# A change to a kernel

A Trainium2 kernel in raw Bass. Each change is traced through the code before it is run; then its result is given, and at the end why.

## The inputs

From the reference program:

~~~python
kernel_name = 'mk_gnn_resnorm_d4_gnn_r16_df1ee5'
~~~

The reference program's inputs, by name, type and shape:

~~~text
x: float32 [6250, 128]
src: int32 [106250]
dst: int32 [106250]
edge_attr_128: float32 [106250, 128]
edge_attr_3: float32 [106250, 3]
L0_gnn_W: float32 [128, 128]
L0_gnn_attn_l: float32 [128]
L0_gnn_attn_r: float32 [128]
L1_gnn_global_feat: float32 [1, 128]
L1_gnn_W_c: float32 [384, 128]
L1_gnn_b_c: float32 [128]
L1_gnn_W1: float32 [128, 128]
L1_gnn_b1: float32 [128]
L1_gnn_W2: float32 [128, 128]
L1_gnn_b2: float32 [128]
L1_gnn_W3: float32 [128, 128]
L1_gnn_b3: float32 [128]
L2_gnn_W1: float32 [128, 128]
L2_gnn_as1: float32 [128]
L2_gnn_ad1: float32 [128]
L2_gnn_We1: float32 [3, 128]
L2_gnn_ae1: float32 [128]
L2_gnn_b1: float32 [128]
L2_gnn_g1: float32 [128]
L2_gnn_be1: float32 [128]
L2_gnn_W2: float32 [128, 128]
L2_gnn_as2: float32 [128]
L2_gnn_ad2: float32 [128]
L2_gnn_We2: float32 [3, 128]
L2_gnn_ae2: float32 [128]
L2_gnn_b2: float32 [128]
L2_gnn_g2: float32 [128]
L2_gnn_be2: float32 [128]
L2_gnn_W3: float32 [128, 128]
L2_gnn_as3: float32 [128]
L2_gnn_ad3: float32 [128]
L2_gnn_We3: float32 [3, 128]
L2_gnn_ae3: float32 [128]
L2_gnn_b3: float32 [128]
L2_gnn_g3: float32 [128]
L2_gnn_be3: float32 [128]
L3_gnn_W1: float32 [5, 128, 128]
L3_gnn_b1: float32 [5, 128]
L3_gnn_W2: float32 [5, 128, 128]
L3_gnn_b2: float32 [5, 128]
L3_gnn_bn1_g: float32 [5, 128]
L3_gnn_bn1_b: float32 [5, 128]
L3_gnn_bn2_g: float32 [5, 128]
L3_gnn_bn2_b: float32 [5, 128]
L3_gnn_bn3_g: float32 [5, 128]
L3_gnn_bn3_b: float32 [5, 128]
~~~

## The kernel

This version passes the check below. Parts that the changes do not touch are left out, as marked.

~~~python
from contextlib import ExitStack
import concourse.bass as bass
from concourse import mybir
F32 = mybir.dt.float32
BF16 = mybir.dt.bfloat16
F16 = mybir.dt.float16
F32R = mybir.dt.float32r
I32 = mybir.dt.int32
ALU = mybir.AluOpType
ACT = mybir.ActivationFunctionType
AX = mybir.AxisListType
P = 128
N = 6250
E = 106250
D = 128
NB = -(-N // P)
GB = 5
NBP = -(-NB // (2 * GB)) * 2 * GB
NP = NBP * P
W = 4
TE = W * P
T = -(-E // TE)
TP = T + 1
U = 16
NG = 8
RT = 16
TG = 1
NTG = RT // TG
TITER = T // RT
assert T % RT == 0
K = -(-(T + NB - 1) // U) * U
KJ = -(-K // P)
KP = KJ * P
KW = KP * W
KS = KP + 2 * U
KT = K + U + 8
AHEAD = 3
# ... lines 38 to 43 stand in the diff
RUN = 16
NV = -(-(W * T) // RUN)
NH = 3
PAIR = 2
C = D + 4
DEN, FS, MAX, ER = 0, 1, D + 1, D + 2
R = D + 1
RC = D + 2
CH = 400
NCH = NP // CH
MASKED = 1.0e30
EMPTY = 5.0e29
EPS = 1e-5
GIN = 5
L1U = 8
ET = W * T
DUMP = NB * P
BINS = NB + 1
HT = ET // 2
ABOVE = 2.0 ** 18
PIECE = 11
assert BINS <= 64 and ET * P < ABOVE
RG = 4
LATE = 12
NT = 5
WD = 504
NWIN = -(-(NB * P) // WD)
NKEY = NB * NWIN
AT = -(-E // P)
SU = 16
STREAMS = 2
PASSES = 3
AK = STREAMS * PASSES * K
assert AK >= AT + NKEY - 1
AJ = -(-AK // P)
assert AJ * P == AK
PER = STREAMS * K
DROP = NB * P * NWIN
assert NV * RUN == ET and NV % 2 == 0
DW = 6
DC = 4 * WD
GS = 4
GROUPS = -(-NB // GS)
XE = 3
X0 = 2 * GROUPS - 2
assert X0 + -(-NB // XE) + 2 < NB
PAD_DST = NBP * P
L2VECS = ("b", "g", "be")
GVECS = ("b1", "b2", "bn1_g", "bn1_b", "bn2_g", "bn2_b", "bn3_g", "bn3_b")
def build(nc, a, out):
    ctx = ExitStack()
    with ctx:
        pe, dve, act, pool, sp = nc.tensor, nc.vector, nc.scalar, nc.gpsimd, nc.sync
        def sb(name, cols, dt=F32, parts=P):
            return ctx.enter_context(nc.sbuf_tensor(name, [parts, cols], dt))
        def dram(name, shape, dt=F32):
            return nc.dram_tensor(name, shape, dt).ap()
        src_pad = dram("src_pad", (TP, TE), I32)
# ... lines 102 to 107 stand in the diff
        sums_t = dram("sums_t", (P, NP))
        by_src = dram("by_src", (ET * P, RC))
        counts = dram("counts", ((NB + 1) * P * NWIN, WD), F16)
        adj = counts.rearrange("(i p w) c -> i p (w c)", p=P, w=NWIN)
        of_steps = dram("of_steps", (2, P, AK))
        step_rows = dram("step_rows", (2, AK), I32)
        joint = dram("joint", (1, 1))
        joint_at = dram("joint_at", (1, 1), I32)
        sorted_ids = dram("sorted_ids", (ET, 2 * P))
        X = sb("x_nodes", NBP * D)
        XTa = sb("xT_a", NP)
        XTb = sb("xT_b", NP)
        ident = sb("ident", P)
        ident_b = sb("ident_b", P, BF16)
        ones = sb("ones", P)
        iota_p = sb("iota_p", 1)
        iota_row = sb("iota_row", P)
        Wst = sb("w_static", 8 * D)
        vec = sb("vectors", 128)
        aff = sb("affine", 2)
        base_col = sb("bin_start", 1)
        stat = sb("stats", 6 * 4 * (NBP // (2 * GB)))
        small = sb("small", 64)
        aloop = sb("aloop", 3)
        rows5 = [sb(f"rows5_{h}", GB * D) for h in range(2)]
        Wcur = sb("w_cur", D + 2)
        cur = sb("cur", 4)
        step_col = sb("step_col", KJ)
        run_dst = sb("run_dst", 1)
        er0 = sb("er_0", NBP)
        step_idx = sb("step_idx", KJ, I32)
        gat_only = ctx.enter_context(ExitStack())
        def gsb(name, cols, dt=F32, parts=P):
            return gat_only.enter_context(nc.sbuf_tensor(name, [parts, cols], dt))
        S = gsb("state", NBP * C)
        dve_tab = gsb("dve_table", 3 * KT, I32, 1)
        act_tab = gsb("act_table", 2 * KT, I32, 1)
        pe_tab = gsb("pe_table", KT, I32, 1)
        freetab = gsb("free_table", T // TG, I32, 1)
        fresh = gsb("new_block", KP)
        src_cols = gsb("src_cols", ET)
        dst_cols = gsb("dst_cols", ET)
        Wext = gsb("w_ext", 4 * (D + 2))
        src_idx = gsb("src_idx", ET, I32)
        extra = gsb("extra_counts", NV * NBP, F16)
        staging = gsb("gat_stage", 2 * GB * RC)
# ... lines 154 to 165 stand in the diff
        um = [XTa[:, (8 + i) * MC:(9 + i) * MC] for i in range(4)]
        pt = [XTb[:, i * MC:(i + 1) * MC] for i in range(8)]
        pw = [XTb[:, 8 * MC + i * TE:8 * MC + (i + 1) * TE] for i in range(4)]
        PS = ctx.enter_context(nc.psum_tensor("ps", [P, 8 * 512], F32))
        src_steps, dst_steps = src_cols[:, 0:PER + STREAMS], dst_cols[:, 0:PER + STREAMS]
        window_ids = src_cols[:, PER:PER + WD // 2].bitcast(mybir.dt.int16)
        evicted = [al_cols[:, i * WD // 2:(i + 1) * WD // 2].bitcast(F16) for i in range(2 * STREAMS)]
        node1 = [Wst[:, i * P:(i + 1) * P].bitcast(BF16) for i in range(4)]
        carry = Wst[:, 4 * P:5 * P].bitcast(F16)
        node2 = [staging[:, i * WD // 2:(i + 1) * WD // 2].bitcast(BF16) for i in range(2 * STREAMS)]
        keep_tab, at_tab = (rows5[i][0:1, :].bitcast(I32) for i in range(2))
        assert 2 * STREAMS * WD // 2 <= KW and PER + 2 * U <= GB * D and PER + WD // 2 <= ET
        pos = S[:, 0:ET].bitcast(I32)
        node_ids = XTb[:, NP - 3328:NP].bitcast(mybir.dt.int16)
        def bank(i, cols=512):
            return PS[:, i * 512:i * 512 + cols]
        sems = {}
        for name in ("chain", "load", "load2", "store", "stage", "mm", "evac", "out",
                     "s_ready", "bcast", "old_max", "masked", "weights", "transposed",
                     "pw_ready", "product", "summed", "leaky", "act_a", "act_b", "m_ready",
                     *[f"rows{g}" for g in range(NTG)], *[f"got{g}" for g in range(NTG)], "tiles",
                     *[f"dl{g}" for g in range(NG)], "fetched", "stats", "added", "eq", "eq2", "ranked", "open", "memset", "room",
                     *[f"ld{h}" for h in range(NT)], *[f"st{h}" for h in range(RG)],
                     *[f"kept{h}" for h in range(NH)]):
            sems[name] = ctx.enter_context(nc.semaphore(name))
        sem_list = list(sems.values())
        q = sems
        sem_range = range(min(s.num for s in sem_list), max(s.num for s in sem_list) + 1)
        assert len(sem_range) == len(sem_list)
        def end_phase(pool_dmas=()):
            for name, count in pool_dmas:
                pool.wait_ge(q[name], count)
            if pool_dmas:
                pool.dma_reset(sem_range)
            nc.all_engine_barrier(sems_to_clear=sem_range)
        def settled(eng):
            eng.sem_inc(q["open"], 1)
        class Serial:
            def __init__(self):
# ... lines 205 to 235 left out
        s(pool, lambda: pool.affine_select(out=ident[:, :], in_=ident[:, :], compare_op=ALU.not_equal,
                                           fill=1.0, base=0, pattern=[[-1, P]], channel_multiplier=1))
        s(pool, lambda: pool.iota(iota_p[:, :], pattern=[[0, 1]], base=0, channel_multiplier=1,
# ... lines 239 to 248 left out
        pad_i = XTb[0:1, 0:TE * TP - E].bitcast(I32)
        dump_i = XTb[0:1, 2048:2048 + TE * TP - E].bitcast(I32)
# ... lines 251 to 265 left out
        n_pad = 3 * (TE * TP - E)
        load(row(flat(ea3_pad)[3 * E:]), XTa[0:1, 0:n_pad])
        tail0 = (ET // L1U - 1) * L1U * P
        load(tail_rows[0:E - tail0, :], a["edge_attr_128"][tail0:E, :])
        left = L1U * P - (E - tail0)
# ... lines 271 to 304 left out
        with nc.allow_non_contiguous_dma(reason="vectors laid along partitions"):
            for i, (dst, src) in enumerate(loads):
                (sp, act)[i % 2].dma_start(dst, src).then_inc(q["load"], 16)
            run_i = XTb[0:NV, 2047:2048].bitcast(I32)
            sp.dma_start(run_i, col(a["dst"][0:E:RUN * P])).then_inc(q["load"], 16)
            firsts = XTb[0:1, 1024:1024 + T].bitcast(I32)
            sp.dma_start(firsts, row(a["dst"][0:1 + (T - 1) * TE:TE])).then_inc(q["load"], 16)
# ... lines 312 to 331 left out
        BC, SLOT, NEED = range(3)
# ... lines 333 to 335 left out
        change = XTb[0:1, 3072:3072 + KP]
# ... lines 337 to 343 left out
        s(dve, lambda: dve.tensor_copy(run_dst[0:NV, :], run_i))
# ... lines 345 to 361 left out
        def by_tile(j, to, pad):
            n = min(P, T - j * P)
            return sp, lambda: sp.dma_start(to[0:n, j * TE:(j + 1) * TE], pad[j * P:j * P + n, :]), 16
        s.together(*[by_step(j, *x) for j in range(KJ) for x in ((dstR, dst_pad, TE), (eaR, ea3_pad, 3 * TE))],
# ... lines 366 to 369 left out
        s.together(*[(dve, lambda j=j, v=dlocR[:, j * TE:(j + 1) * TE]: dve.tensor_scalar(
            v, v, b128[:, j:j + 1], None, ALU.subtract)) for j in range(KJ)])
        s(dve, lambda: dve.tensor_copy(dlocB, dlocR))
        s.together((sp, lambda: sp.dma_start(dloc_rows[0:KP, :].rearrange("(j p) e -> p j e", p=P),
                                             dlocB.rearrange("p (j e) -> p j e", e=TE)), 16),
                   (sp, lambda: sp.dma_start(dloc_rows[KP:KP + NG, :], dlocB[0:NG, 0:TE]), 16))
# ... lines 376 to 382 left out
        s(dve, lambda: dve.tensor_copy(src_cols[:, :], alR[:, 0:ET]))
        s(dve, lambda: dve.tensor_copy(src_idx[:, :], alR[:, 0:ET]))
        s(dve, lambda: dve.tensor_copy(dlocR, dstT))
        to_cols(dlocR, alR)
        s(dve, lambda: dve.tensor_copy(dst_cols[:, :], alR[:, 0:ET]))
        again = XTa[:, 0:ET - RUN]
        s(dve, lambda: dve.tensor_tensor(again, alR[:, RUN:ET], alR[:, 0:ET - RUN], ALU.is_equal))
        s(dve, lambda: dve.scalar_tensor_tensor(dst_cols[:, RUN:], again, 0.25, dst_cols[:, RUN:], ALU.mult, ALU.add))
# ... lines 391 to 398 left out
        steptab = XTb[0:1, 0:3 * KP].bitcast(I32)
        s.together(*[(sp, lambda r=r, o=r * KP: sp.dma_start(
            steptab[:, o:o + KP].rearrange("a (j p) -> a j p", p=P),
            rows5[0][r * KJ:(r + 1) * KJ, 0:P].bitcast(I32)), 16) for r in range(3)])
        rowtab = lambda r, o, n=K: steptab[:, r * KP + o:r * KP + o + n]
# ... lines 404 to 414 left out
        s(dve, lambda: dve.tensor_scalar(change, change, MASKED / C, None, ALU.mult))
        s(pe, lambda: pe.matmul(PS[:, 0:KP], ones[0:1, :], change, start=True, stop=True))
        s(dve, lambda: dve.tensor_copy(fresh[:, :], PS[:, 0:KP]))
# ... lines 418 to 421 left out
        for l in range(3):
            w0 = VB[f"We{l}0"]
            s(pe, lambda: pe.matmul(PS[:, 3 * l:3 * l + 3], vcol(f"ae{l}").to_broadcast([P, P]),
# ... lines 425 to 445 left out
        def positions():
            size = HT
            hits = [XTa[:, i * size:(i + 1) * size] for i in range(15)] + \
                [XTb[:, i * size:(i + 1) * size] for i in range(15)] + \
                [ring[:, i * size:(i + 1) * size] for i in range(20)]
            hit = [v.bitcast(BF16) for v in hits]
            assert len(hit) >= BINS
# ... lines 453 to 457 left out
            count, cum = S[:, ET:2 * ET], S[:, 5 * KW:5 * KW + ET]
            whole = count.bitcast(I32)
            pieces = S[:, 5 * KW + ET:5 * KW + ET + HT].bitcast(F16)
            best = S[:, 0:ET]
# ... lines 462 to 482 left out
            def matrices():
                s.together((dve, lambda: dve.tensor_scalar(lower, iota_row[:, :], iota_p[:, :], None, ALU.is_gt)),
                           (dve, lambda: dve.tensor_scalar(below[:, 0:64], iota_row[:, 0:64], iota_p[:, :], None, ALU.is_gt)),
                           (dve, lambda: dve.tensor_scalar(below[:, 64:P], iota_row[:, 0:64], iota_p[:, :], None, ALU.is_gt)),
# ... lines 487 to 490 left out
            def bin_starts():
# ... lines 492 to 494 left out
                s(pe, lambda: pe.matmul(PS[:, 1024:1025], below[0:64, :], cum[0:64, ET - 1:ET], start=True, stop=True))
# ... lines 496 to 503 left out
            def rank_bins():
                s.wait(pe)
                for b in range(BINS):
                    if b >= 4:
                        pe.wait_ge(q["summed"], b - 3)
                    for h in range(2):
                        to = PS[:, b % 4 * 1024 + h * 512:b % 4 * 1024 + h * 512 + HT]
                        pe.matmul(to, earlier, hit[b][:, h * HT:(h + 1) * HT], start=True, stop=False)
                        m = pe.matmul(to, choose[:, b:b + 1].to_broadcast([P, P]), pieces[:, h * HT:(h + 1) * HT],
# ... lines 513 to 535 left out
                s(dve, lambda: dve.tensor_copy(dst.rearrange("p (j k w) -> p j w k", j=KJ, w=W),
                                               PS[:, 2048:2048 + KW].rearrange("p (j w k) -> p j w k", j=KJ, w=W)))
            for l in range(3):
                for c in range(3):
                    v = eaR.rearrange("p (n c) -> p n c", c=3)[:, :, c]
                    w = vl[:, 3 * l + c:3 * l + c + 1]
                    if c == 0:
                        s(dve, lambda: dve.tensor_scalar(alR, v, w, None, ALU.mult))
                    else:
                        s(dve, lambda: dve.scalar_tensor_tensor(alR, v, w, alR, ALU.mult, ALU.add))
                to_cols(alR, al_cols[:, (l + 1) * KW:(l + 2) * KW])
            s(dve, lambda: dve.memset(al_cols[:, 0:KW], 0.0))
        def extra_counts(s):
            at, block = XTa[:, 3072:3072 + ET], XTa[:, 3072 + ET:3072 + 2 * ET]
            whole = XTa[:, 3072 + 2 * ET:3072 + 3 * ET].bitcast(I32)
            room = 3072 + 2 * ET
            size = P + NBP
            one = [XTa[:, room + i * size // 2:room + (i + 1) * size // 2].bitcast(BF16) for i in range(8)]
            off = [XTa[:, room + 4 * size + i * size:room + 4 * size + (i + 1) * size] for i in range(2)]
            whole = XTa[:, 3072 + 2 * ET:3072 + 3 * ET].bitcast(I32)
            s(dve, lambda: dve.tensor_copy(whole, src_cols[:, :]))
            s(dve, lambda: dve.tensor_scalar(whole, whole, 7, None, ALU.logical_shift_right))
            s(dve, lambda: dve.tensor_copy(block, whole))
            s(dve, lambda: dve.scalar_tensor_tensor(at, block, -float(P), src_cols[:, :], ALU.mult, ALU.add))
            s(dve, lambda: dve.tensor_scalar(block, block, 1.0, None, ALU.add))
            s(dve, lambda: dve.tensor_copy(whole, dst_cols[:, :]))
            same = XTa[:, 3072 + 3 * ET:3072 + 4 * ET]
            s(dve, lambda: dve.tensor_copy(same, whole))
            s(dve, lambda: dve.tensor_tensor(same, dst_cols[:, :], same, ALU.is_gt))
            s(dve, lambda: dve.tensor_tensor(block, block, same, ALU.mult))
            s(dve, lambda: dve.tensor_scalar(block, block, -1.0, 1.0, ALU.mult, ALU.add))
            s(dve, lambda: dve.tensor_scalar(at, at, -1.0, None, ALU.mult))
            def make(v):
                if v == 0:
                    s.wait(act)
                if v >= 8:
                    act.wait_ge(q["product"], v - 7)
                act.activation(off[v % 2][:, 0:P], iota_row[:, :], ACT.Abs, bias=at[:, v:v + 1])
                act.activation(off[v % 2][:, P:size], iota_row[:, 0:NBP], ACT.Abs, bias=block[:, v:v + 1]
                               ).then_inc(q["act_a"], 1)
# ... lines 576 to 581 stand in the diff
            for v in range(ET):
                r = v // RUN
                if v % RUN == 0 and r >= 4:
                    pe.wait_ge(q["evac"], r - 3)
                pe.wait_ge(q["eq"], v + 1)
# ... lines 587 to 592 stand in the diff
            n = ET // L1U
            rows_of = a["edge_attr_128"]
            tiled = lambda v: v.rearrange("(t p) f -> p t f", p=P)
            s = Serial()
            number_nodes(s)
            for g in range(n):
                b = g % RG
                if g == RG:
                    edge_scores(s)
                    source_steps(s)
                    make = extra_counts(s)
                src = rows_of[g * L1U * P:(g + 1) * L1U * P, :] if g < n - 1 else tail_rows
                for eng in (sp, act):
# ... lines 606 to 611 stand in the diff
                    for v in range((g - LATE) * ET // (n - LATE), (g - LATE + 1) * ET // (n - LATE)):
                        make(v)
                pool.wait_ge(q[f"ld{b}"], 16 * (g // RG + 1))
                pool.wait_ge(q["stage"], 2 * (g + 1))
                settled(pool)
                for u in range(L1U):
                    pool.indirect_dma_start(by_src[:, :],
# ... lines 619 to 624 stand in the diff
                m = min(512, n - o)
                s(pe, lambda: pe.matmul(PS[:, o:o + m], ones[0:1, :], row[:, o:o + m], start=True, stop=True))
            count_below(s, n, ids, out)
        def count_below(s, n, ids, out):
            for j in range(out.shape[1]):
                s(dve, lambda: dve.tensor_scalar(XTa[:, 0:n], PS[:, 0:n], ids[:, j:j + 1], 0.0, ALU.is_le, ALU.add,
                                                 accum_out=out[:, j:j + 1]))
        def to_rows(s, cols, n, kj, tabs, dt=I32):
            s(pe, lambda: pe.transpose(PS[0:n * kj, 1024:1024 + P], cols, ident[:, :]))
            s(dve, lambda: dve.tensor_copy(rows5[0][0:n * kj, 0:P].bitcast(dt), PS[0:n * kj, 1024:1024 + P]))
            s.together(*[(sp, lambda r=r: sp.dma_start(tabs[r].rearrange("a (j p) -> a j p", p=P),
                                                       rows5[0][r * kj:(r + 1) * kj, 0:P].bitcast(dt)), 16)
                         for r in range(n)])
        def mod(s, out, src, tmp, k, factor):
            s(dve, lambda: dve.tensor_copy(tmp, src))
            s(dve, lambda: dve.tensor_scalar(tmp, tmp, k - 1, None, ALU.bitwise_and))
            s(dve, lambda: dve.tensor_copy(out, tmp))
            s(dve, lambda: dve.tensor_scalar(out, out, float(factor), None, ALU.mult))
        def number_nodes(s):
            rows = [(XTa if o < 3 else XTb)[:, o % 3 * 1664:(o % 3 + 1) * 1664] for o in range(4)]
            s.together((pool, lambda: pool.iota(step_col[:, :], pattern=[[P, KJ]], base=0, channel_multiplier=1,
                                                allow_small_or_imprecise_dtypes=True)),
                       *[(pool, lambda o=o, v=v: pool.iota(v, pattern=[[1, 1664]], base=o * 1664, channel_multiplier=0,
                                                           allow_small_or_imprecise_dtypes=True))
                         for o, v in enumerate(rows)])
            s.together(*[(dve, lambda o=o, v=v: dve.tensor_copy(node_ids[:, o * 1664:(o + 1) * 1664], v))
                         for o, v in enumerate(rows)])
        def source_steps(s):
            kc, tc, bc = step_col[:, :], XTb[:, 8:8 + KJ], XTb[:, 16:16 + KJ]
            ti = XTb[:, 32:32 + KJ].bitcast(I32)
            tabR = XTb[:, 64:64 + 5 * KJ]
            r = lambda i: tabR[:, i * KJ:(i + 1) * KJ]
            starts, ends = XTb[:, 128:128 + T], XTb[:, 1024:1024 + T]
            s(dve, lambda: dve.tensor_copy(starts, node_ids[:, 0:T]))
            s(dve, lambda: dve.tensor_scalar(ends, starts, float(TE), base_col[:, :], ALU.mult, ALU.is_ge))
            s(pe, lambda: pe.matmul(PS[:, 0:T], ones[0:NB + 1, :], ends[0:NB + 1, :], start=True, stop=True))
            s(dve, lambda: dve.tensor_scalar(ends, PS[:, 0:T], 1.0, float(NB - 1), ALU.subtract, ALU.min))
            s(dve, lambda: dve.memset(ends[:, 0:1], 0.0))
            s(dve, lambda: dve.tensor_tensor(starts, starts, ends, ALU.add))
# ... lines 664 to 676 left out
            to_rows(s, tabR, 5, KJ, [XTa[0:1, i * KS + U:i * KS + U + KP].bitcast(I32) for i in range(5)])
# ... lines 678 to 685 left out
            s(dve, lambda: dve.tensor_copy(XTa[0:1, o + RG:o + T // RG].bitcast(I32),
                                           starts[0:1, RG:T - 3 * RG:RG]))
        def adjacency_steps():
# ... lines 689 to 756 left out
            for c, cols in enumerate((src_cols, dst_cols)):
                s.together(*[(pe, lambda g=g, n=min(P, ET - g * P): pe.transpose(
                    PS[0:n, g * P:(g + 1) * P], cols[:, g * P:g * P + n], ident[:, :])) for g in range(full + 1)])
                s.together((dve, lambda: dve.tensor_copy(ids[:, 0:full, c * P:(c + 1) * P],
                                                         PS[:, 0:full * P].rearrange("p (g c) -> p g c", c=P))),
                           (dve, lambda: dve.tensor_copy(ids[0:ET - full * P, full, c * P:(c + 1) * P],
                                                         PS[0:ET - full * P, full * P:(full + 1) * P])))
            s.together((sp, lambda: sp.dma_start(sorted_ids[0:full * P, :].rearrange("(g p) c -> p g c", p=P),
                                                 ids[:, 0:full, :]), 16),
                       (sp, lambda: sp.dma_start(sorted_ids[full * P:ET, :], ids[0:ET - full * P, full, :]), 16))
# ... lines 767 to 770 left out
            for c in range(2):
                v = of_step[:, :, c * P:(c + 1) * P]
                s(dve, lambda: dve.tensor_tensor(
                    v, v, r(c).rearrange("p (j a) -> p j a", a=1).to_broadcast([P, AJ, P]), ALU.subtract))
# ... lines 775 to 813 left out
        def feature_to_node(src, t, c, func, scale, shift):
            pe.sem_inc(q["mm"], 2 * GB)
            dve.sem_inc(q["evac"], 2)
            with act.Fori(0, HALF) as it:
                for h in range(2):
                    act.wait_ge(q["mm"], it * (2 * GB) + (h + 1) * GB)
                    act.activation(rows5[h][:, :], src[:, bass.ds((it * 2 + h) * (GB * P), GB * P)],
                                   func, bias=shift, scale=scale).then_inc(q["stage"], 1)
# ... lines 822 to 829 left out
        def linear(src, w, dst, bias, func=None, scale=None, shift=None, second=None, norm=None):
            if func is not None:
                with act.Fori(0, NCH // 2) as it:
                    for h in range(2):
                        act.wait_ge(q["mm"], it * 2 + h + 1)
                        act.activation(rows5[h][:, 0:CH], src[:, bass.ds((it * 2 + h) * CH, CH)], func,
                                       bias=shift, scale=scale).then_inc(q["stage"], 1)
# ... lines 837 to 871 left out
        def stats_of(src, i, size, n, done, count):
            dve.wait_ge(q[done], count)
            settled(dve)
            dve.bn_stats(stat[:, bass.ds(i * 6, 6)], src[:, bass.ds(i * size, n)]).then_inc(q["stats"], 1)
# ... lines 876 to 887 left out
        def relu_norm(src, gamma, beta):
            width_of = lambda w: min(WD, NB * P - w * WD)
            for w in range(NWIN):
                v = src[:, w * WD:w * WD + width_of(w)]
                act.activation(v, v, ACT.Relu, bias=aff[:, 1:2], scale=aff[:, 0:1]).then_inc(q["stage"], 1)
# ... lines 893 to 896 left out
        def conv_out(bias, gamma, beta):
# ... lines 898 to 905 left out
            def stage(it, h):
                dve.wait_ge(q["mm"], it * (2 * GB) + (h + 1) * GB)
                settled(dve)
                dve.tensor_tensor(rows5[h][:, :].rearrange("p (b c) -> p b c", c=D), group_src(S, C)(it * 2 + h),
                                  w[:, bass.ds((it * 2 + h) * GB, GB)].rearrange("p (b a) -> p b a", a=1)
                                  .to_broadcast([P, GB, D]), ALU.mult).then_inc(q["stage"], 1)
# ... lines 912 to 936 left out
        def layer_norm():
            st = XTa[:, 0:6 * NBP]
            v = st.rearrange("p (b c) -> p b c", c=6)
# ... lines 940 to 946 left out
            def stats(g):
                for i in range(LU):
                    dve.bn_stats(st[:, 6 * i:][:, bass.ds(g * (6 * LU), 6)], X[:, i * D:][:, bass.ds(g * (LU * D), D)]
# ... lines 950 to 973 left out
            with act.Fori(0, own // LU) as g:
                for i in range(LU):
                    act.activation(at(X, i, g, D), at(X, i, g, D), ACT.Identity, bias=at(shift, i, g, 1),
                                   scale=at(rstd, i, g, 1))
# ... lines 978 to 982 left out
        def project(keep):
# ... lines 984 to 989 left out
            for h in range(2):
                sp.sem_inc(q[f"st{h}"], 16)
            def stage(g, h):
                act.wait_ge(q["mm"], g + 1)
                act.activation(rows5[h][:, :], XTa[:, bass.ds(g * (GB * P), GB * P)],
                               ACT.Identity, bias=aff[:, 1:2], scale=aff[:, 0:1]).then_inc(q["stage"], 1)
            def rows_out(it, h):
                act.wait_ge(q["mm"], it * 2 + h + 3)
                act.wait_ge(q[f"st{h}"], it * 16 + 16)
# ... lines 999 to 1022 left out
            with dve.Fori(0, HALF) as it:
                for h in range(2):
                    dve.wait_ge(q["out"], (it * 2 + h) * 2 + 6)
                    for b0, n in ((0, 3), (3, GB - 3)):
                        o = h * 1024 + b0 // 3 * 512
                        v = PS[:, o:o + n * W2].rearrange("p (b c) -> p b c", c=W2)
                        st = S[:, bass.ds((it * 2 + h) * (GB * C) + b0 * C, n * C)] \
                            .rearrange("p (b c) -> p b c", c=C)
                        if keep:
                            dve.tensor_copy(st[:, :, FS:FS + D], v[:, :, 0:D])
                            dve.tensor_scalar(st[:, :, MAX:MAX + 1], v[:, :, D:D + 1], cur[:, 3:4], None, ALU.add)
                            to = st[:, :, ER:ER + 1]
# ... lines 1035 to 1038 left out
            with sp.Fori(0, HALF) as it:
                for h in range(2):
                    sp.wait_ge(q["out"], (it * 2 + h) * 2 + 6)
                    sp.dma_start(gat_rows[bass.ds((it * 2 + h) * (GB * P), GB * P), :]
                                 .rearrange("(b p) f -> p b f", p=P),
                                 gst[h].rearrange("p (b c) -> p b c", c=RC)).then_inc(q[f"st{h}"], 16)
            for h in range(2):
                sp.wait_ge(q[f"st{h}"], 16 * HALF + 16)
# ... lines 1047 to 1088 left out
        def keep_pair(eng, begin, n):
            h = n % NH
            eng.wait_ge(q[f"rows{h}"], 16 * PAIR * W * (n // NH + 1))
            eng.dma_start(gathered[begin // PAIR + n, :, :], held[h]).then_inc(q[f"kept{h}"], 16)
# ... lines 1093 to 1096 left out
        def gather_first_layer(begin, end):
            first, pairs = begin // PAIR, (end - begin) // PAIR
            assert begin % PAIR == 0 and end % PAIR == 0
            each = PAIR * W
            for n in range(pairs):
                h = n % NH
                if n >= NH:
                    pool.wait_ge(q[f"kept{h}"], 16 * (n // NH))
                for u in range(each):
                    i = first_tile(first + n) * W + u
                    pool.indirect_dma_start(held[h][:, u * RC:(u + 1) * RC], None, gat_rows[:, :],
                                            bass.IndirectOffsetOnAxis(src_idx[:, i:i + 1], 0)
                                            ).then_inc(q[f"rows{h}"], 16)
            return [(f"kept{h}", 16 * ((pairs + NH - 1 - h) // NH)) for h in range(NH)]
        def stream_first_layer():
            direct = [g for g in range(RT) if not is_stored(g)]
            assert RT % (2 * PAIR) == 0 and SOON <= RT
# ... lines 1114 to 1159 left out
        NODE, COL, BLOCK = range(3, 6)
        LIMIT = {BC: (0, NB * C), SLOT: (0, (RT - 1) * W * RC), NEED: (1, T), NODE: (0, NB * P), COL: (0, ET - W),
# ... lines 1162 to 1186 left out
        def gat_edges(al0, streamed=False, turn=None):
# ... lines 1188 to 1195 left out
            node_row = window_ids[:, 0:P].rearrange("p (a n) -> p a n", a=1).to_broadcast([P, STREAMS, P])
# ... lines 1197 to 1213 left out
            def make_nodes(n, u, have):
                if have(2):
                    dve.wait_ge(q["added"], n * STREAMS - STREAMS)
                dve.tensor_tensor(node1[u % 4].rearrange("p (x n) -> p x n", n=P), node_row,
                                  src_steps[:, u * STREAMS:][:, bass.ds((n - u) * STREAMS, STREAMS)]
                                  .rearrange("p (x a) -> p x a", a=1).to_broadcast([P, STREAMS, P]), ALU.is_equal)
# ... lines 1220 to 1235 left out
            def evict_counts(n, u, have):
                for x in range(STREAMS):
                    act.wait_ge(q["added"], n * STREAMS + x + 1)
                    if have(2):
                        act.wait_ge(q[f"st{u % 2 * STREAMS + x}"], (n - u) * 8 + u // 2 * 16)
                    act.activation(evicted[u % 2 * STREAMS + x], tile(x), ACT.Copy).then_inc(q["out"], 1)
            def store_counts(n, u, later):
                for x in range(STREAMS):
                    act.wait_ge(q["out"], n * STREAMS + x + 1)
                    act.dma_start(counts[bass.ds(store_at[later % 2 * STREAMS + x], P, step=NWIN), :],
                                  evicted[u % 2 * STREAMS + x]).then_inc(q[f"st{u % 2 * STREAMS + x}"], 16)
            def pe_body(n, u, have, look):
                if have(0):
                    pe.wait_ge(q["s_ready"], n + 1)
                    if have(wide_scores):
                        pe.wait_ge(q["masked"], n + 1 - wide_scores)
                    for w in range(W):
                        m = pe.transpose(spread(u)[:, w * P:(w + 1) * P],
                                         s_col[u % 4][:, w:w + 1].to_broadcast([P, P]), ident[:, :])
                    m.then_inc(q["bcast"], 1)
                if have(7):
                    v = (u - 7) % U
                    pe.wait_ge(q["pw_ready"], n - 6)
                    if have(9):
                        pe.wait_ge(q["summed"], n - 8)
                    for w in range(W):
                        m = pe.matmul(bank(BO + v % 2, R), pw[v % 4][:, w * P:(w + 1) * P],
                                      ring[:, w * RC:][:, bass.ds(look(SLOT, -PE_LAG), R)], start=w == 0, stop=w == W - 1)
                    m.then_inc(q["product"], 1)
                if have(5):
                    v = (u - 5) % U
                    pe.wait_ge(q["weights"], n - 4)
                    for w in range(W):
                        m = pe.transpose(bank(BP + v % 2)[:, w * P:(w + 1) * P], pt[v % 8][:, w * P:(w + 1) * P],
                                         ident[:, :])
                    m.then_inc(q["transposed"], 1)
                if have(0) and not streamed:
                    add_counts(n, u, have)
            def scores(n, u, slot):
                dve.wait_ge(q["fetched"], n + 1)
                el = ring[:, RC - 1:][:, bass.ds(slot, W, step=RC)]
                dve.tensor_tensor(s_col[u % 4][:, :], el, al_cols[:, u * W:][:, bass.ds((n - u) * W + al0, W)], ALU.add
                                  ).then_inc(q["s_ready"], 1)
            def next_max(n, u, look):
                dve.scalar_tensor_tensor(sm[(u + 1) % 8][:, TE + 1:TE + 2], sm[u % 8][:, TE:TE + 1],
# ... lines 1281 to 1300 stand in the diff
                    v = (u - 8) % U
                    st = S[:, bass.ds(look(BC, -DVE_LAG), R)]
                    dve.wait_ge(q["product"], n - 7)
                    if have(9):
                        dve.wait_ge(q["summed"], n - 8)
                    dve.scalar_tensor_tensor(st, st, pt[v % 8][:, TE + 1:TE + 2], bank(BO + v % 2, R),
                                             ALU.mult, ALU.add).then_inc(q["summed"], 1)
                if have(1):
                    w = um[(u - 1) % 4]
                    dve.wait_ge(q["act_a"], n)
                    dve.scalar_tensor_tensor(w, w, 0.2, w, ALU.mult, ALU.min).then_inc(q["leaky"], 1)
                if have(0):
# ... lines 1313 to 1324 stand in the diff
                    scores(i, i, slot)
                dve.tensor_scalar(sm[0][:, TE + 1:TE + 2], S[:, MAX:MAX + 1], 1.0, None, ALU.mult
                                  ).then_inc(q["old_max"], 1)
            def act_body(n, u, have, look):
                if have(0):
                    if not have(1):
                        act.wait_ge(q["tiles"], AHEAD)
                        act.sem_inc(q["fetched"], AHEAD)
                    act.wait_ge(q["tiles"], look(NEED, AHEAD))
                    act.sem_inc(q["fetched"], 1)
                    act.wait_ge(q["masked"], n + 1)
                    if have(4):
# ... lines 1337 to 1343 stand in the diff
                    if have(10):
                        act.wait_ge(q["product"], n - 9)
                    act.activation(pw[v % 4], bank(BP + v % 2, TE), ACT.Copy).then_inc(q["pw_ready"], 1)
                if have(2):
                    v = (u - 2) % U
                    act.wait_ge(q["leaky"], n - 1)
                    if have(10):
                        act.wait_ge(q["summed"], n - 9)
                    act.activation(pt[v % 8], um[v % 4], ACT.Exp, bias=um[v % 4][:, TE:TE + 1], scale=-1.0
                                   ).then_inc(q["weights"], 1)
                if not streamed and u % 2 == 0 and (have(0) or have(1)):
                    store_at[:] = rows_of(act, 2 * U, 2 * STREAMS, at_tab, n, DROP + NWIN - 1)
                if have(1) and not streamed:
# ... lines 1357 to 1366 stand in the diff
            pipeline(dve, dve_body, DVE_LAG, dve_tab, DVE_ROWS, 1, dve_first)
            pipeline(act, act_body, ACT_LAG, act_tab, ACT_ROWS, 1)
            if not streamed:
                for i in range(2 * STREAMS):
                    act.wait_ge(q[f"st{i}"], 16 * K // 2)
            for g in range(NG):
                act.wait_ge(q[f"dl{g}"], 16 * (K // NG + (g < NG - 1)))
            end_phase(rows_done)
        def source_sums():
            dve.memset(S[:, :], 0.0).then_inc(q["memset"], 1)
            dve.wait_ge(q["memset"], 1)
            K2 = T + NB - 1
            tab = lambda r: XTa[0:1, r * KS:(r + 1) * KS].bitcast(I32)
            fr = XTa[0:1, 5 * KS:5 * KS + T // RG].bitcast(I32)
            sum_rows = [(NODE, 0), (COL, 0), (NEED, 0), (BLOCK, -2)]
            eqs = [XTb[:, i * TE:(i + 1) * TE] for i in range(4)]
            group = RG * W * RC
            seen = [sp.alloc_register(f"seen{i}") for i in range(1)]
            def load(g, h, done=None):
                if done is not None:
                    sp.wait_ge(q["product"], done)
                    sp.wait_ge(q["stage"], g * 2 - 6)
                sp.dma_start(ring[:, h * group:(h + 1) * group].rearrange("p (t c) -> p t c", c=RC),
                             by_src[bass.ds(g * (RG * TE), RG * TE), :].rearrange("(t p) c -> p t c", p=P)
                             ).then_inc(q[f"ld{h}"], 16)
            for h in range(RG):
                load(h, h)
            loads, pairs = T // RG, (EARLY - FIRST) // PAIR
            kept_now = 0
            for g in range(RG, loads):
                sp.load(seen, fr[0:1, g:g + 1])
                load(g, g % RG, counts_of(sp, seen)[0])
                while kept_now < pairs and (kept_now + 1) * (loads - RG - 4) <= (g - RG - 2) * pairs:
                    keep_pair(sp, FIRST, kept_now)
                    kept_now += 1
            for n in range(kept_now, pairs):
                keep_pair(sp, FIRST, n)
            with act.Fori(0, T // RT) as it:
                for h in range(RG):
                    act.wait_ge(q[f"ld{h}"], it * 16 + 16)
                    v = ring[:, h * group:(h + 1) * group].rearrange("p (t c) -> p t c", c=RC)
                    for o, to in ((D, src_cols), (D + 1, dst_cols)):
                        act.activation(to[:, bass.ds((it * RG + h) * (RG * W), RG * W)], v[:, :, o], ACT.Copy
# ... lines 1410 to 1418 left out
            def dve_body(n, u, have, look):
                if have(0):
# ... lines 1421 to 1423 left out
                    dve.tensor_tensor(
                        eqs[u % 4].rearrange("p (w n) -> p w n", n=P),
                        node_ids[:, bass.ds(look(NODE, 0), P)].rearrange("p (a n) -> p a n", a=1).to_broadcast([P, W, P]),
                        src_cols[:, bass.ds(look(COL, 0), W)].rearrange("p (w a) -> p w a", a=1).to_broadcast([P, W, P]),
                        ALU.is_equal).then_inc(q["eq"], 1)
                if have(2):
                    v = (u - 2) % SU
                    st = S[:, bass.ds(look(BLOCK, -2), D)]
# ... lines 1432 to 1434 left out
                    dve.tensor_tensor(st, st, bank(v % 4, D), ALU.add).then_inc(q["summed"], 1)
# ... lines 1436 to 1439 left out
        def second_layer(l, following):
# ... lines 1441 to 1448 left out
            def rectify(w):
                if w >= 2:
                    act.wait_ge(q["mm"], w - 1)
                act.activation(rows5[w % 2][:, 0:width_of(w)], XTa[:, w * WD:w * WD + width_of(w)], ACT.Relu,
                               bias=aff[:, 1:2], scale=aff[:, 0:1]).then_inc(q["stage"], 1)
# ... lines 1454 to 1486 left out
        def aggregate(l, first):
# ... lines 1488 to 1543 left out
            def rectify(g):
# ... lines 1545 to 1547 left out
                act.activation(rows5[g % 2][:, 0:n], XTb[:, g * GS * P:g * GS * P + n], ACT.Copy if first else ACT.Relu,
                               **({} if first else dict(bias=aff[:, 1:2], scale=aff[:, 0:1]))).then_inc(q["stage"], 1)
# ... lines 1550 to 1589 left out
            def extras_split():
                rest, top = rows5[0][0:NV, 0:D], rows5[0][0:NV, D:2 * D]
                part = lambda i: V3[0:NV, i * D:(i + 1) * D]
                dve.wait_ge(q["bcast"], 1)
                s(dve, lambda: dve.tensor_copy(top, sums[0:NV, D:2 * D]))
                s(dve, lambda: dve.tensor_tensor(rest, sums[0:NV, 0:D], top, ALU.add))
# ... lines 1596 to 1628 left out
            def extra_sums(e):
                if e == 0:
                    pe.wait_ge(q["evac"], GROUPS)
                m = pe.matmul(sums, extra_r[:, e * NV:e * NV + P], H2[:, e * 2 * D:(e + 1) * 2 * D], start=e == 0,
# ... lines 1633 to 1650 left out
            def pe_program():
                turn_group(0)
                turn_group(1)
                for n in range(2 * NB):
# ... lines 1655 to 1662 left out
                    if n % NB == NB - 1:
                        for w in parts[n // NB]:
                            for x in range(3):
                                m = pe.matmul(bank_of(w), V3[0:NV, x * D:(x + 1) * D],
                                              run_hit[0:NV, w * WD:w * WD + width_of(w)], start=False, stop=x == 2)
# ... lines 1668 to 1693 left out
        def divide_state():
# ... lines 1695 to 1698 left out
            s(dve, lambda: dve.tensor_tensor(Sf, Sf,
                                             den.rearrange("p (b a) -> p b a", a=1).to_broadcast([P, NBP, D]),
# ... lines 1701 to 1764 left out
        kept_extra = XTa[:, 0:NV * NBP].bitcast(F32)
# ... lines 1766 to 1768 left out
        s.together((dve, lambda: dve.tensor_copy(kept_extra.rearrange("p (b c) -> p c b", c=NV),
                                                 extra[:, :].rearrange("p (c b) -> p c b", b=NBP))),
                   (act, lambda: act.dma_start(share, joint[:, :].to_broadcast([P, 1])), 16),
# ... lines 1772 to 1787 left out
        wide_extra = NB * NV + P - NV
# ... lines 1789 to 1796 left out
        assert DW * WD + 2 * tile1 <= NP
        s = Serial()
        for o in range(0, NB * P, NB * P // 2):
            s(pool, lambda: pool.iota(XTb[:, 0:NB * P // 2], pattern=[[1, NB * P // 2]], base=o, channel_multiplier=0,
                                      allow_small_or_imprecise_dtypes=True))
            s(dve, lambda: dve.tensor_scalar(run_hit[0:NV, o:o + NB * P // 2], XTb[0:NV, 0:NB * P // 2],
                                             run_dst[0:NV, :], None, ALU.is_equal))
        s(dve, lambda: dve.memset(XTa[:, NB * NV:wide_extra], 0.0))
# ... lines 1805 to 1819 left out
        S = sb("last_state", NBP * C)
# ... lines 1821 to 1846 left out
~~~

## The check

Each version is built for the chip and then run in the instruction-level simulator with its race detector on. The run must end, and the outputs must be finite and agree with the reference within bounds. A version can fail by a data race, a semaphore race, a deadlock, NaN or inf, wrong values, a read of memory that it has not written, or a refusal by the build. The simulator fills memory that was never written with NaN and refuses most reads of bytes that still belong to an earlier tile.

## Change 1, to the kernel above

~~~diff
--- before.py
+++ after.py
@@ -38,6 +38,8 @@
 PE_LAG, DVE_LAG, ACT_LAG = 7, 8, 6
 SOON = 3
 assert KT >= AHEAD + DVE_LAG + K
+MS, MADE = 4, 3
+assert (KP + NG) % MS == 0 and MADE * MS >= NG
 FIRST = 14
 EARLY = 86
 STORED = T // 2
@@ -102,6 +104,7 @@
         dst_pad = dram("dst_pad", (TP, TE), I32)
         ea3_pad = dram("ea3_pad", (TP, TE * 3))
         dloc_rows = dram("dloc_rows", (KP + NG, TE), BF16)
+        mask_rows = dram("mask_rows", (KP + NG, P, TE), BF16)
         tail_rows = dram("tail_rows", (L1U * P, D))
         gat_rows = dram("gat_rows", (NP, RC))
         gathered = dram("gathered_0", (T // PAIR, P, PAIR * W * RC))
@@ -154,12 +157,12 @@
         gst = [staging[:, h * GB * RC:(h + 1) * GB * RC] for h in range(2)]
         al_cols = gsb("al_cols", 4 * KW + AHEAD * W)
         ring = gsb("ring", RT * W * RC)
-        rows_mask = gsb("rows_mask", (NG + 4) * TE // 2)
-        dl = [rows_mask[:, g * TE // 2:(g + 1) * TE // 2].bitcast(BF16) for g in range(NG)]
-        mask = [rows_mask[:, (NG + g) * TE // 2:(NG + g + 1) * TE // 2].bitcast(BF16) for g in range(4)]
+        rows_mask = gsb("rows_mask", MADE * MS * TE // 2)
+        mask = [rows_mask[:, g * TE // 2:(g + 1) * TE // 2].bitcast(BF16) for g in range(NG)]
+        made = [rows_mask[:, i * MS * TE // 2:(i + 1) * MS * TE // 2].bitcast(BF16) for i in range(MADE)]
         size = PAIR * W * RC
         held = [staging[:, 0:size], rows_mask[:, 0:size], rows_mask[:, size:2 * size]]
-        assert len(held) == NH and 2 * size <= (NG + 4) * TE // 2
+        assert len(held) == NH and 2 * size <= MADE * MS * TE // 2
         s_col = [gsb(f"s_col{i}", W) for i in range(4)]
         MC = TE + 2
         sm = [XTa[:, i * MC:(i + 1) * MC] for i in range(8)]
@@ -576,6 +579,8 @@
                 act.wait_ge(q["act_a"], v + 1)
                 act.activation(one[v % 8], off[v % 2], ACT.Relu, bias=1.0, scale=-1.0).then_inc(q["eq"], 1)
             for r in range(NV):
+                for i in range(masks_before(r), masks_before(r + 1)):
+                    make_masks(i)
                 dve.wait_ge(q["product"], (r + 1) * RUN)
                 dve.tensor_copy(extra[:, r * NBP:(r + 1) * NBP], PS[:, r % 4 * 512:r % 4 * 512 + NBP]
                                 ).then_inc(q["evac"], 1)
@@ -587,6 +592,27 @@
                 pe.matmul(PS[:, r % 4 * 512:r % 4 * 512 + NBP], one[v % 8][:, 0:P], one[v % 8][:, P:size],
                           start=v % RUN == 0, stop=v % RUN == RUN - 1).then_inc(q["product"], 1)
             return make
+        NMADE = (KP + NG) // MS
+        BEGIN = RG + 1
+        def masks_before(r):
+            groups = ET // L1U
+            return 0 if r == 0 else min(NMADE, LATE - BEGIN + (r - 1) * RUN * (groups - LATE) // ET)
+        def load_numbers(i):
+            b = i % MADE
+            if i >= MADE:
+                sp.wait_ge(q[f"st{b}"], 16 * (i // MADE))
+            sp.dma_start(made[b].rearrange("p (s e) -> p s e", e=TE),
+                         dloc_rows[i * MS:(i + 1) * MS, :].rearrange("(a s) e -> a s e", a=1)
+                         .to_broadcast([P, MS, TE])).then_inc(q[f"dl{b}"], 16)
+        def make_masks(i):
+            b = i % MADE
+            dve.wait_ge(q[f"dl{b}"], 16 * (i // MADE + 1))
+            dve.tensor_scalar(made[b], made[b], iota_p[:, :], MASKED, ALU.not_equal, ALU.mult).then_inc(q["m_ready"], 1)
+        def store_masks(i):
+            b = i % MADE
+            sp.wait_ge(q["m_ready"], i + 1)
+            sp.dma_start(mask_rows[i * MS:(i + 1) * MS, :, :].rearrange("s p e -> p s e"),
+                         made[b].rearrange("p (s e) -> p s e", e=TE)).then_inc(q[f"st{b}"], 16)
         def sort_rows():
             group = L1U * RC
             buf = lambda b: ring[:, b * group:(b + 1) * group].rearrange("p (t c) -> p t c", c=RC)
@@ -606,6 +632,10 @@
                     if g >= RG:
                         eng.wait_ge(q[f"rows{b}"], 16 * L1U * (g // RG))
                 sp.dma_start(buf(b)[:, :, 0:D], tiled(src)).then_inc(q[f"ld{b}"], 16)
+                if 0 <= g - BEGIN < NMADE:
+                    load_numbers(g - BEGIN)
+                if 0 <= g - BEGIN - 2 < NMADE:
+                    store_masks(g - BEGIN - 2)
                 for o, t in ((D, src_cols), (D + 1, dst_cols)):
                     act.activation(buf(b)[:, :, o], t[:, g * L1U:(g + 1) * L1U], ACT.Copy).then_inc(q["stage"], 1)
                 if g >= LATE:
@@ -619,6 +649,8 @@
                                             bass.IndirectOffsetOnAxis(pos[:, g * L1U + u:g * L1U + u + 1], 0),
                                             ring[:, b * group + u * RC:b * group + (u + 1) * RC], None
                                             ).then_inc(q[f"rows{b}"], 16)
+            for b in range(MADE):
+                sp.wait_ge(q[f"st{b}"], 16 * len(range(b, NMADE, MADE)))
             end_phase([(f"rows{b}", 16 * L1U * (n // RG)) for b in range(RG)])
         def count_until(s, row, n, ids, out):
             for o in range(0, n, 512):
@@ -1281,20 +1313,16 @@
                                          fresh[:, u:][:, bass.ds(n - u, 1)],
                                          S[:, MAX:][:, bass.ds(look(BC, 1), 1)],
                                          ALU.add, ALU.min).then_inc(q["old_max"], 1)
-            def make_mask(n, u):
-                g = u % NG
-                dve.wait_ge(q[f"dl{g}"], (n - u) * (16 // NG) + 16 * (u // NG + 1))
-                dve.tensor_scalar(mask[u % 4], dl[g], iota_p[:, :], MASKED, ALU.not_equal,
-                                  ALU.mult).then_inc(q["m_ready"], 1)
             def dve_body(n, u, have, look):
                 m = sm[u % 8]
                 if have(0):
-                    dve.wait_ge(q["m_ready"], n + 1)
+                    g = u % NG
+                    dve.wait_ge(q[f"dl{g}"], (n - u) * (16 // NG) + 16 * (u // NG + 1))
                     dve.wait_ge(q["bcast"], n + 1)
                     dve.wait_ge(q["old_max"], n + 1)
                     settled(dve)
                     dve.tensor_tensor_reduce(out=m[:, 0:TE], in0=spread(u)[:, 0:TE],
-                                             in1=mask[u % 4], scale=1.0,
+                                             in1=mask[g], scale=1.0,
                                              scalar=m[:, TE + 1:TE + 2], op0=ALU.add, op1=ALU.min,
                                              accum_out=m[:, TE:TE + 1]).then_inc(q["masked"], 1)
                 if have(8):
@@ -1313,12 +1341,9 @@
                     scores(n + AHEAD, u + AHEAD, look(SLOT, AHEAD))
                     dve.wait_ge(q["masked"], n + 1)
                     next_max(n, u, look)
-                    make_mask(n + 2, u + 2)
                     if not streamed:
                         make_nodes(n + 1, (u + 1) % U, lambda d: have(d - 1))
             def dve_first(slots):
-                make_mask(0, 0)
-                make_mask(1, 1)
                 if not streamed:
                     make_nodes(0, 0, lambda d: d == 0)
                 for i, slot in enumerate(slots):
@@ -1337,7 +1362,7 @@
                         act.wait_ge(q["weights"], n - 3)
                     act.activation(um[u % 4], sm[u % 8], ACT.Identity, bias=S[:, ER:][:, bass.ds(look(BC, 0), 1)]
                                    ).then_inc(q["act_a"], 1)
-                    load_dl(n + NG - 1, (u + NG - 1) % NG)
+                    load_mask(n + NG - 1, (u + NG - 1) % NG)
                 if have(6):
                     v = (u - 6) % U
                     act.wait_ge(q["transposed"], n - 5)
@@ -1357,10 +1382,11 @@
                     store_counts(n - 1, (u - 1) % U, u)
                 if have(0) and not streamed:
                     evict_counts(n, u, have)
-            def load_dl(n, g):
-                act.dma_start(dl[g], dloc_rows[bass.ds(n, 1), :].to_broadcast([P, TE])).then_inc(q[f"dl{g}"], 16)
+            def load_mask(n, g):
+                act.dma_start(mask[g], mask_rows[bass.ds(n, 1), :, :].rearrange("a p e -> (a p) e")
+                              ).then_inc(q[f"dl{g}"], 16)
             for g in range(NG - 1):
-                load_dl(g, g)
+                load_mask(g, g)
             if not streamed:
                 load_steps()
             pipeline(pe, pe_body, PE_LAG, pe_tab, PE_ROWS, 4)
~~~

### Trace

1. The diff, hunk by hunk.
 - Constants MS=4 and MADE=3, with one assert.
 - New DRAM tensor `mask_rows` (264, 128, 512) bf16.
 - `rows_mask` is re-cut: `mask` is 8 slots of 256 fp32 columns, and `made` is 3 slots of 1024 columns over the same bytes. `dl` and the old `mask` are gone.
 - The DVE loop of `extra_counts` gains `make_masks`.
 - New helpers use `dl{0..2}`, `st{0..2}` and `m_ready`.
 - The SP loop of `sort_rows` gains loads, stores and three tail waits.
 - `gat_edges` drops `make_mask`; the reduce waits on `dl{g}` and reads `mask[g]`.
 - ACT loads a 128x512 slab instead of a broadcast row.

2. Constants. NB=49, T=208, K=KP=256, ET=832, NV=52. KP+NG=264, so 264%4=0, and MADE*MS=12 >= 8. NMADE=66. `rows_mask` was 12*256=3072 columns and is now 3*4*256=3072, so SBUF does not grow. `held` needs 2*1040=2080 <= 3072. `mask` ends at column 2048 and each `made[b]` holds 2048 bf16 values.

3. Does the DVE loop make all 66 masks once each? `masks_before(r)` is 0 at r=0, then min(66, 7+(r-1)*1472//832). So r=0 makes 0..6, and r=1 makes up to masks_before(2)=8, which is mask 7. r=2 goes up to 7+2944//832=10, masks 8 and 9. At r-1=34 the term is 60 and the minimum caps at 66. The ranges abut and end at masks_before(52)=66. SP loads i at g=i+5 (5..70) and stores at g=i+7 (7..72), inside n=104.

4. Can SP and DVE block each other over the slots? At g=8 SP runs `load_numbers(3)`, which waits `st0 >= 16`. Store 0 was issued at g=7 after `m_ready >= 1`, and DVE makes mask 0 after load 0 (g=5), before any product wait. Load 6 at g=11 needs `st0 >= 32`, from store 3 at g=10. Masks 0..6 need no product.

5. The first mask behind a product wait is 7, made after `product >= 16`. SP stores it at g=14. Product 16 needs ACT's v=15. ACT makes v 0..8 at g=12 and 9..17 at g=13. ACT at g=13 waits for the scatters of group 9, whose row load SP issued at g=9. No cycle.
 Middle trip: r=20 starts at mask 7+19*1472//832=40, stored at g=47. It needs product 320, so v=319, made when (g-11)*832//92 >= 320, at g=47. ACT at g=47 waits for the scatters of group 43, and SP issues the row load of group 47 before `store_masks(40)`. That closes as well, with four groups of slack.

6. The opposite direction: does DVE, stuck on a mask load, starve PE's `evac` wait and so ACT, pool and SP? Evacuation r=20 needs masks through masks_before(21)-1=41, loaded at SP g=46. PE needs that evacuation at its own r=24, v=384, which ACT makes only at g=53. SP at g=46 needs scatters of group 42, hence ACT's stage at g=42, earlier than 53. The margin is about seven groups. At the end, masks stop at r=35 and SP has no mask work after g=72. No deadlock here.

7. Are the semaphores met by one increment chain? Load i+3 on `dl{b}` follows the full `st{b}` count of store i, which follows `m_ready`, which follows DVE's `dl` wait. One DMA per semaphore is in flight, which is what the Trainium skill's page on DMA demands: only the full 16 means landed. The waits are 16*(i//3+1) on `dl` and 16*(i//3) on `st`. The tail waits `st0..2` at 16*22=352, and 22*3=66 stores. All precede `end_phase`, which clears the range.

8. Bytes and operands. `dloc_rows` has rows 0..255 and 256..263 written in the setup, the latter by `dloc_rows[KP:KP + NG, :]`, so 66*4=264 rows exist. That code also fills `src_cols`, which `sort_rows` already consumes. The broadcast source is [128,4,512] and the view of `made[b]` is the same shape. All are bf16, so SP's HWDGE casts nothing. The store permutes `s p e` to `p s e` on the DRAM side only; partitions stay in dim 0 of the SBUF side. 512 runs of 1 KiB are far below the descriptor limit.

9. The in-place `tensor_scalar` has identical input and output addresses. In a two-port mode each port writes exactly the element it read, so the partial-overlap hazard does not arise. The result is 0 where the number equals the partition and 1e30 elsewhere, in bf16, as before.

10. Does anything else live in `rows_mask` during `sort_rows`? Its printed users besides `made` are `mask`, in `gat_edges`, and `held`, for the first-layer gather and `keep_pair`; `sort_rows` calls none of them. The printed scratch views of `positions` lie in XTa, XTb, `ring` and S. The definitions of `eaR`, `alR` and `vl` are left out; no printed line puts them in `rows_mask`.

11. `gat_edges`, slot reuse. ACT at step n issues `load_mask(n + 7, (u + 7) % 8)` into the slot of step n-1. DVE read that slot in the reduce of n-1, and ACT has passed `act.wait_ge(q["masked"], n + 1)`. At n=0 the load goes to slot 7, never loaded before. At n=16, row 23 goes to slot 7, last read at step 15, and `masked >= 17` covers it.

12. `gat_edges`, counts. DVE waits (n-u)*2+16*(u//8+1). For n=0 that is 16; n=9: 32; n=24 (u=8): 32+32=64, and slot 0 has had rows 0, 8, 16, 24, four loads. The last step, n=255, wants 480+32=512 on `dl7`, which is 32 loads. Rows reach 255+7=262 < 264. ACT's closing wait is 33 loads for g<7 and 32 for g=7: 263 in all, equal to 256+7.

13. What went with the removed `m_ready` wait? It was there for the DVE write of `mask[u % 4]`, now a DMA write covered by `dl{g}`. The reduce keeps `bcast` and `old_max`; `next_max` keeps `masked`; `scores` is covered by `bcast >= n+1` for the `s_col` slot of n-1. `leaky` and `summed` have their own waits. `make_nodes` waits on `added`. No neighbour leaned on the removed instruction.

14. The slab read: `mask_rows[bass.ds(n, 1), :, :]` with `(a p) e` merges a size-1 dim of stride 65536 with stride 512*128, which is contiguous. The offset stays below 35 MB. Destination is [128,512] bf16 in SBUF from ACT, a legal HWDGE copy. Its DRAM writes were waited through `st` before the barrier, and `al_cols`, also filled in `sort_rows`, shows that `gat_edges` comes later.

15. Weighing. No fault was found. The riskiest new access is the slab DMA into `mask[(u + 7) % 8]`, closed by the `masked >= n + 1` wait. Next is the SP/DVE/ACT loop in `sort_rows`, closed by the schedule of steps 5 and 6. Residual doubt lies in left-out buffer placements. The forecast is that the version passes.

Verdict before the run: it passes the check (chance of passing: 88 in 100).

### Result

The version passed the check. It also gave the right result on a Trainium2 chip.

## Why change 1 passed

A near version deadlocked:

~~~text
DeadlockException: Deadlock detected!
simulate(): machine quiescent with 39 timeline(s) still parked — deadlock:
  core 0 I-1828: parked on SemWait { wait: SyncWait { sync_type: semaphore, id: 115, ant_name: Some("product"), wait_mode: sem_ge_imm, wait_value: Some(176), wait_reg: None }, receive_overhead_ns: 7 }
  core 0 I-2367: parked on SemWait { wait: SyncWait { sync_type: semaphore, id: 165, ant_name: Some("eq"), wait_mode: sem_ge_imm, wait_value: Some(172), wait_reg: None }, receive_overhead_ns: 29 }
[cut]
~~~

From that version to this one:

~~~diff
--- before.py
+++ after.py
@@ -580,5 +580,5 @@
                 act.activation(one[v % 8], off[v % 2], ACT.Relu, bias=1.0, scale=-1.0).then_inc(q["eq"], 1)
             for r in range(NV):
-                for i in range(r * NMADE // NV, (r + 1) * NMADE // NV):
+                for i in range(masks_before(r), masks_before(r + 1)):
                     make_masks(i)
                 dve.wait_ge(q["product"], (r + 1) * RUN)
@@ -594,4 +594,8 @@
             return make
         NMADE = (KP + NG) // MS
+        BEGIN = RG + 1
+        def masks_before(r):
+            groups = ET // L1U
+            return 0 if r == 0 else min(NMADE, LATE - BEGIN + (r - 1) * RUN * (groups - LATE) // ET)
         def load_numbers(i):
             b = i % MADE
@@ -629,8 +633,8 @@
                         eng.wait_ge(q[f"rows{b}"], 16 * L1U * (g // RG))
                 sp.dma_start(buf(b)[:, :, 0:D], tiled(src)).then_inc(q[f"ld{b}"], 16)
-                if 0 <= g - LATE < NMADE:
-                    load_numbers(g - LATE)
-                if 0 <= g - LATE - 1 < NMADE:
-                    store_masks(g - LATE - 1)
+                if 0 <= g - BEGIN < NMADE:
+                    load_numbers(g - BEGIN)
+                if 0 <= g - BEGIN - 2 < NMADE:
+                    store_masks(g - BEGIN - 2)
                 for o, t in ((D, src_cols), (D + 1, dst_cols)):
                     act.activation(buf(b)[:, :, o], t[:, g * L1U:(g + 1) * L1U], ACT.Copy).then_inc(q["stage"], 1)
~~~

The riskiest place is the ring SP, DVE, PE, ACT, Pool in `sort_rows`. SP's `store_masks` waits for `m_ready`, DVE makes later masks only after `product` counts, and those need ACT's `make(v)`. ACT at group g waits for the scatters of group g-4, which need SP's row load g-4.

The near version made masks `r * NMADE // NV` onwards and stored mask i at g=i+13. The message fits it exactly. `product` 176 is likely DVE's wait at r=10, with masks 0..12 made. `eq` 172 is likely PE at v=171, since ACT had finished g=30 (v up to 170). SP, not named in the printed part, would then sit at g=26 in `store_masks(13)`. Row load 27 is missing, so ACT stops at g=31, where v=175 would be made.

Here `masks_before(11)` is 7+14720//832=24, so DVE has masks 0..23 before it waits for `product` 176. Mask 24 is stored at g=31, after row load 31, while ACT at g=31 needs only group 27. `masks_before` together with the start at `BEGIN` keeps that gap of four groups. The rule comes from the code: no engine's in-order wait may need work queued behind it.

The trace in hindsight. Step 5 decided it: it follows a mask behind a product wait around the ring and finds the row load four groups ahead. Its figures recount correctly.

Step 6 is wrong in "which ACT makes only at g=53": g=53 ends at v=378, and v=384 falls in g=54 (v 379..387). The margin over SP's g=46 is therefore eight groups, not "about seven groups"; the conclusion stands.

Step 14 is wrong in "with stride 512*128": the partition dim steps 512 elements, and only the size-1 dim steps 65536.

Steps 8 and 10 rested partly on left-out setup and placements; the passing run settles them for the simulator. The chip run gave the right result.

To carry over. When side work is interleaved into an in-order pipeline, tabulate per group how much each engine has issued before its next blocking wait. Check that every producer stays ahead of the consumer it indirectly waits for, at a middle trip as well as the first.
